# A change to a kernel

A Trainium2 kernel in raw Bass. Each change is traced through the code before it is run; then its result is given, and at the end why.

## The inputs

From the reference program:

~~~python
kernel_name = 'mk_vit_tower_d1_tok_img1024_r4_00c221'
~~~

The reference program's inputs, by name, type and shape:

~~~text
x: float32 [64, 3, 84, 84]
L0_tok_pixel_masks: float32 [4, 1, 168, 168]
L0_tok_conv_w: float32 [256, 3, 14, 14]
L0_tok_class_emb: float32 [256]
L0_tok_la_ln_q_g: float32 [256]
L0_tok_la_ln_q_b: float32 [256]
L0_tok_la_wq: float32 [256, 256]
L0_tok_la_ln_kv_g: float32 [256]
L0_tok_la_ln_kv_b: float32 [256]
L0_tok_la_wkv: float32 [256, 512]
L0_tok_la_proj_w: float32 [256, 256]
L0_tok_la_proj_b: float32 [256]
L0_tok_ga_ln_q_g: float32 [256]
L0_tok_ga_ln_q_b: float32 [256]
L0_tok_ga_wq: float32 [256, 256]
L0_tok_ga_ln_kv_g: float32 [256]
L0_tok_ga_ln_kv_b: float32 [256]
L0_tok_ga_wkv: float32 [256, 512]
L0_tok_ga_proj_w: float32 [256, 256]
L0_tok_ga_proj_b: float32 [256]
L0_tok_mod_w: float32 [256, 256]
L0_tok_mod_b: float32 [256]
L0_attn_Wq: float32 [2, 256, 256]
L0_attn_Wk: float32 [2, 256, 256]
L0_attn_Wv: float32 [2, 256, 256]
L0_attn_Wb: float32 [2, 256, 8]
L0_attn_Wo: float32 [2, 256, 256]
L0_attn_onorm_w: float32 [2, 32]
L0_attn_norm1_w: float32 [2, 256]
L0_attn_norm2_w: float32 [2, 256]
L0_attn_Wg: float32 [2, 256, 1408]
L0_attn_Wd: float32 [2, 704, 256]
L0_attn_final_norm_w: float32 [256]
L0_ffn_w_gate: float32 [704, 256]
L0_ffn_w_up: float32 [704, 256]
L0_ffn_w_down: float32 [256, 704]
~~~

## The kernel

This version passes the check below. Parts that the changes do not touch are left out, as marked.

~~~python
from contextlib import ExitStack
import concourse.bass as bass
from concourse import mybir
ALU = mybir.AluOpType
ACT = mybir.ActivationFunctionType
AX = mybir.AxisListType
F32 = mybir.dt.float32
I32 = mybir.dt.int32
P = 128
C = 256
CH = C // P
H = 8
DH = C // H
HP = P // DH
IMGS = 64
SLOTS = 5
NT = IMGS * SLOTS
NW = 4 * IMGS
NP_ = 9
KC, KP = 5, 118
GRP = 3 * P
LAYERS = 2
INTER = 704
FC = 6
HALVES = 2
NG = 20
PJ = 5
NB = NG // 2
EPS_LN, EPS_RMS = 1e-5, 1e-6
SCALE = C ** -0.5
(V_CLS, V_LQG, V_LQB, V_LKG, V_LKB, V_LPB, V_GQG, V_GQB, V_GKG, V_GKB, V_GPB, V_MB, V_N1, V_N2, V_FW,
 V_ON) = (0, 2, 4, 6, 8, 10, 12, 14, 16, 18, 20, 22, 24, 28, 32, 34)
NVEC = 36
T_KV, T_Q, T_PR, T_GQ, T_GKV, T_GP, T_MOD = 0, 1024, 1536, 2048, 2560, 3584, 4096
NTW = 4608
L_Q, L_K, L_VB, L_B, L_O, L_G, L_D = 0, 512, 1024, 1552, 1568, 2080, 4896
NLW = 6432
K_ID, K_BLK, K_AP, K_IC, K_LV = 0, 128, 256, 384, 416
NK = 576
LEVELS = 5
NBW = INTER // 16
ROUND_HALF, ROUND_ONE, ROUND_TWO = 1.5 * 2 ** 22, 1.5 * 2 ** 23, 1.5 * 2 ** 24
TIE_DOWN = 1.0 - 2.0 ** -22
def build(nc, xp, cw_d, vec_d, wt_d, wl_d, wf_d, cst_d, out):
    ctx = ExitStack()
    with ctx:
        def sb(name, shape, dt=F32):
            return ctx.enter_context(nc.sbuf_tensor(name, shape, dt))
# ... lines 49 to 136 left out
        ps = ctx.enter_context(nc.psum_tensor("ps", [P, 8, 512], F32))
        def bank32(b, r):
            return ps[r, b, 0:NT].rearrange("p (g n) -> p g n", n=32)
        def both(x, q):
            return x[32 * q:32 * q + 32, :, :].rearrange("p (a g) n -> p a (g n)", a=2)
# ... lines 142 to 147 left out
        def tw(at):
            return wt[:, at:at + 512].rearrange("p (c n) -> p c n", c=CH)
        def lw(at, n=C, c=CH):
            return wl[:, at:at + c * n].rearrange("p (c n) -> p c n", c=c)
# ... lines 152 to 161 left out
        EACH = {
            "lwa": 16, "lwb": 16, "x": 4, "n_sq": 2, "n_ms": 2, "n_rs": 4, "h": 4, "k_mm": 1, "q2_mm": 1, "bt_mm": 1,
            "v_mm": 1, "silu": 10, "ss_mm": 2, "rkq": 4, "kq": 5, "wbx": 1, "ap_mm": 3, "ap": 3, "y_mm": 2 * LEVELS, "y": 2 * (LEVELS - 1),
            "z_mm": 2 * (LEVELS - 1), "t": 4 * LEVELS, "u1_mm": 2, "u1": 1, "u1_two": 1, "r_mm": 2, "b2": 2, "u2_mm": 2, "u2": 1, "u2_two": 1,
            "o_mm": 1, "osq": 1, "oss": 1, "ors": 2, "on": 1, "o_t": 1, "oT": 3, "wo_mm": 2, "up_mm": FC, "sg": FC,
            "act": FC, "dn_mm": 2,
        }
        S = {n: ctx.enter_context(nc.semaphore("s_" + n)) for n in (*once.split(), *EACH)}
        s_x = [ctx.enter_context(nc.semaphore(f"s_patches{g}")) for g in range(6)]
        s_dq = ctx.enter_context(nc.semaphore("s_quant_step"))
        blk_ = ctx.enter_context(nc.Block())
        def load_layer(sp, l, what):
            if what == 0:
                sp.dma_start(wl[:, 0:L_G], wl_d[l, :, 0:L_G]).then_inc(S["lwa"], 16)
            else:
                sp.dma_start(wl[:, L_G:NLW], wl_d[l, :, L_G:NLW]).then_inc(S["lwb"], 16)
# ... lines 178 to 234 left out
        def rsqrt(act_, out_, in_, sem, eps, scale=1.0, k=None, layer=None):
            nc.scalar.activation(out_, in_, ACT.Ln, bias=eps, scale=scale).then_inc(S[sem], 1)
            act_.wait_ge(S[sem], k if layer is None else EACH[sem] * layer + k)
            nc.scalar.activation(out_, out_, ACT.Exp, scale=-0.5).then_inc(S[sem], 1)
# ... lines 239 to 241 left out
            def square_group(g):
                if g == 3:
                    act_.wait_ge(S["stat_mm"], 1)
                for c in range(CH):
                    act_.wait_ge(S["copied"], 2 * g + c + 1)
                    nc.scalar.activation(sq[:, c, g % 3 * GRP:(g % 3 + 1) * GRP], pecT[:, c, g * GRP:(g + 1) * GRP],
                                         ACT.Square).then_inc(S["squared"], 1)
# ... lines 249 to 258 left out
            def red_sq(hf):
                if hf:
                    act_.wait_ge(S["var_mm"], hf)
                act_.wait_ge(S["centered"], hf + 1)
                nc.scalar.activation(redq[:, :, :], redc[:, :, :], ACT.Square).then_inc(S["csq"], 1)
            def red_rs(hf):
                act_.wait_ge(S["var_mm"], hf + 1)
                if hf:
                    act_.wait_ge(S["lnq"], 4 * hf)
                rsqrt(act_, rsr[:, :], ps[:, 5, 128:256], "rstd", EPS_LN, k=2 * hf + 1)
            def q_copy(hf):
                act_.wait_ge(S["q_mm"], hf + 1)
                nc.scalar.copy(q_sb[:, hf, :], ps[:, 5, 256:512]).then_inc(S["q"], 1)
            def rk_half(hf):
                act_.wait_ge(S["stat_mm"], hf + 1)
                rsqrt(act_, rk[:, hf, :], ps[:, 7 - hf, 0:NP_], "rk", EPS_LN, k=2 * hf + 1)
            def keep_v(un):
                hf, uu = divmod(un, 5)
                n = min(2, NP_ - 2 * uu)
                act_.wait_ge(S["kv_mm"], un + 1)
                nc.scalar.copy(v_sb[:, hf, 2 * uu:2 * uu + n, :],
                               ps[:, 2 + un % 2, 0:n * C].rearrange("p (n c) -> p n c", n=n)
                               ).then_inc(S["v_kept"], 1)
# ... lines 282 to 326 left out
            def norm(l, half):
                act_.wait_ge(S["x"], EACH["x"] * l + 2 + 2 * half)
                nc.scalar.activation(sqx[:, :, :], xT[:, :, :], ACT.Square).then_inc(S["n_sq"], 1)
                act_.wait_ge(S["n_ms"], EACH["n_ms"] * l + half + 1)
                rsqrt(act_, rs[:, :], ps[:, 0, 0:NT], "n_rs", EPS_RMS, k=2 * half + 1, layer=l)
# ... lines 332 to 416 left out
        def _(dve):
            v = nc.vector
            steps = [0]
            def step(ins):
                steps[0] += 1
                ins.then_inc(s_dq, 1)
                dve.wait_ge(s_dq, steps[0])
# ... lines 424 to 428 left out
                def each(x):
                    return x.unsqueeze(2).broadcast_to([p, nb, 16])
# ... lines 431 to 455 left out
            def copy_group(g):
                for c in range(CH):
                    i = 2 * g + c
                    dve.wait_ge(S["conv"], i + 1)
                    v.tensor_copy(pecT[:, c, g * GRP:(g + 1) * GRP], ps[:, i % 4, 0:GRP]).then_inc(S["copied"], 1)
# ... lines 461 to 488 left out
            def red_a(hf):
                cols = slice(hf * P, (hf + 1) * P)
                dve.wait_ge(S["red_mm"], hf + 1)
                v.tensor_scalar(redT[:, :, cols], ps[:, 4, 0:C].rearrange("p (c n) -> p c n", c=2), 1.0 / NP_, None,
                                ALU.mult).then_inc(S["red"], 1)
            def red_b(hf):
                cols = slice(hf * P, (hf + 1) * P)
                dve.wait_ge(S["mean_mm"], hf + 1)
                dve.wait_ge(S["red"], hf + 1)
                v.tensor_tensor(redc[:, :, :], redT[:, :, cols],
                                ps[:, 5, 0:P].unsqueeze(1).broadcast_to([P, CH, P]), ALU.subtract
                                ).then_inc(S["centered"], 1)
            def red_c(hf):
                dve.wait_ge(S["rstd"], 2 * hf + 2)
                dve.wait_ge(S["centered"], hf + 1)
                if hf:
                    dve.wait_ge(S["q_mm"], hf)
                for c in range(CH):
                    v.scalar_tensor_tensor(lnq[:, c, :], redc[:, c, :], vec[:, V_LQG + c:V_LQG + c + 1], rsr[:, :],
                                           ALU.mult, ALU.mult).then_inc(S["lnq"], 1)
                dve.wait_ge(S["lnq"], 4 * hf + 2)
                for c in range(CH):
                    v.tensor_scalar(lnq[:, c, :], lnq[:, c, :], vec[:, V_LQB + c:V_LQB + c + 1], None,
                                    ALU.add).then_inc(S["lnq"], 1)
            ku = [0]
            def k_signal(ins):
                ku[0] += 1
                ins.then_inc(S["k_used"], 1)
            def scores_bias(hf):
                dve.wait_ge(S["q"], hf + 1)
                dve.wait_ge(S["kvb"], 1)
                if ku[0]:
                    dve.wait_ge(S["k_used"], ku[0])
                else:
                    dve.wait_ge(S["u"], 3)
                k_signal(v.tensor_tensor(prod[:, 0, :], q_sb[:, hf, :], kvb[:, 0:C], ALU.mult))
                dve.wait_ge(S["k_used"], ku[0])
                k_signal(v.tensor_reduce(qkb[:, hf, :], prod[:, 0, :].rearrange("p (h d) -> p h d", h=H), AX.X,
                                         ALU.add))
            def scores(un):
                hf, uu = divmod(un, 5)
                n = min(2, NP_ - 2 * uu)
                dve.wait_ge(S["kv_mm"], un + 1)
                dve.wait_ge(S["k_used"], ku[0])
                v.tensor_tensor(prod[:, 0:n, :], ps[:, un % 2, 0:n * C].rearrange("p (n c) -> p n c", n=n),
                                q_sb[:, hf, :].unsqueeze(1).broadcast_to([P, n, C]), ALU.mult
                                ).then_inc(S["k_used"], 1)
                ku[0] += 1
                dve.wait_ge(S["k_used"], ku[0])
                k_signal(v.tensor_reduce(sc[:, hf, 2 * uu:2 * uu + n, :].rearrange("p n h -> p (n h)"),
                                         prod[:, 0:n, :].rearrange("p n (h d) -> p (n h) d", h=H), AX.X, ALU.add))
            def softmax_a(hf):
                def nh(x):
                    return x.unsqueeze(1).broadcast_to([P, NP_, H])
# ... lines 543 to 555 left out
                def nh(x):
                    return x.unsqueeze(1).broadcast_to([P, NP_, H])
# ... lines 558 to 581 left out
            def local(hf):
                dve.wait_ge(S["aggr_t"], hf + 1)
                if hf:
                    dve.wait_ge(S["proj_mm"], hf)
                v.tensor_copy(aggT[:, :, :], ps[:, 4, 0:C].rearrange("p (c n) -> p c n", c=2)).then_inc(S["aggT"], 1)
                dve.wait_ge(S["proj_mm"], hf + 1)
                cols = slice(hf * P, (hf + 1) * P)
                for c in range(CH):
                    v.scalar_tensor_tensor(locT[:, c, cols], ps[:, 5, c * P:(c + 1) * P],
                                           vec[:, V_LPB + c:V_LPB + c + 1], redT[:, c, cols], ALU.add, ALU.add
                                           ).then_inc(S["loc"], 1)
# ... lines 593 to 679 left out
            def normed(l, half, at):
                dve.wait_ge(S["n_rs"], EACH["n_rs"] * l + 2 * half + 2)
                dve.wait_ge(S["x"], EACH["x"] * l + 2 + 2 * half)
                for c in range(CH):
                    w = vec[:, at + 2 * l + c:at + 2 * l + c + 1]
                    v.scalar_tensor_tensor(hT[:, c, :], xT[:, c, :], w, rs[:, :], ALU.mult, ALU.mult
                                           ).then_inc(S["h"], 1)
            def layer(l):
# ... lines 688 to 699 left out
                for i, (pj, n) in enumerate(((0, 2), (2, 2), (4, 1))):
                    b = 4 * (i % 2)
                    dve.wait_ge(S["ap_mm"], EACH["ap_mm"] * l + i + 1)
                    v.tensor_tensor(apm[:, 4 * pj:4 * (pj + n), :].rearrange("p (j h) n -> p h j n", h=HP),
                                    ps[:, b:b + 4, 0:n * P].rearrange("p h (j n) -> p h j n", j=n),
                                    map_.unsqueeze(1).unsqueeze(1).broadcast_to([P, HP, n, P]), ALU.mult
                                    ).then_inc(S["ap"], 1)
                dve.wait_ge(S["kq"], EACH["kq"] * l + 5)
                for lev in range(LEVELS):
# ... lines 709 to 794 left out
        def _(pe):
            mm = nc.tensor.matmul
            def norm_sum(out_, src, weights):
                for c in range(CH):
                    last = mm(out_, weights, src[:, c], start=(c == 0), stop=(c == CH - 1))
                return last
            def conv(g):
                pe.wait_ge(s_x[g], 16)
                for c in range(CH):
                    i = 2 * g + c
                    if i >= 4:
                        pe.wait_ge(S["copied"], i - 3)
                    for k in range(KC):
                        last = mm(ps[:, i % 4, 0:GRP], cwc[:, k, c * P:(c + 1) * P], xg[:, g, k, :],
                                  start=(k == 0), stop=(k == KC - 1))
                    last.then_inc(S["conv"], 1)
            def red(hf):
                pe.wait_ge(S["xsum"], 8 * hf + 8)
                if hf:
                    pe.wait_ge(S["red"], hf)
                for c in range(CH):
                    for k in range(KC):
                        last = mm(ps[:, 4, c * P:(c + 1) * P], cw[:, k, c * P:(c + 1) * P], xs[:, hf, k, :],
                                  start=(k == 0), stop=(k == KC - 1))
                last.then_inc(S["red_mm"], 1)
            def red_mean(hf):
                pe.wait_ge(S["red"], hf + 1)
                if hf:
                    pe.wait_ge(S["q"], hf)
                norm_sum(ps[:, 5, 0:P], redT[:, :, hf * P:(hf + 1) * P], ones[:, :]).then_inc(S["mean_mm"], 1)
            def red_var(hf):
                pe.wait_ge(S["csq"], hf + 1)
                norm_sum(ps[:, 5, P:2 * P], redq[:, :, :], ones[:, :]).then_inc(S["var_mm"], 1)
            def query(hf):
                pe.wait_ge(S["lnq"], 4 * hf + 4)
                for c in range(CH):
                    last = mm(ps[:, 5, C:2 * C], lnq[:, c, :], tw(T_Q)[:, c, :], start=(c == 0), stop=(c == CH - 1))
                last.then_inc(S["q_mm"], 1)
            def stat(hf):
                pe.wait_ge(S["squared"], 6 * hf + 6)
                for t in range(NP_):
                    for c in range(CH):
                        last = mm(ps[:, 7 - hf, t:t + 1], sq[:, c, t * P:(t + 1) * P], ones[:, 0:1],
                                  start=(c == 0), stop=(c == CH - 1))
                last.then_inc(S["stat_mm"], 1)
            def kv(un):
                hf, uu = divmod(un, 5)
                n = min(2, NP_ - 2 * uu)
                if un >= 2:
                    pe.wait_ge(S["k_used"], K_AT[un - 2])
                    pe.wait_ge(S["v_kept"], un - 1)
                for w in range(2):
                    for t in range(n):
                        i = NP_ * hf + 2 * uu + t
                        for c in range(CH):
                            last = mm(ps[:, 2 * w + un % 2, t * C:(t + 1) * C], pecT[:, c, i * P:(i + 1) * P],
                                      wkvg[:, c, w * C:(w + 1) * C], start=(c == 0), stop=(c == CH - 1))
                last.then_inc(S["kv_mm"], 1)
            K_AT = [2 + 2 * (un + 1) + (4 if un >= 5 else 0) for un in range(10)]
            pe.wait_ge(S["cwc"], 3)
            conv(0)
            pe.wait_ge(S["ones"], 1)
            pe.wait_ge(S["vecs"], 16)
            norm_sum(ps[:, 7, 0:1], vec[:, V_CLS:V_CLS + 2].unsqueeze(2), ones[:, :]).then_inc(S["cls_mm"], 1)
            conv(1)
            pe.wait_ge(S["cls_v"], 1)
            norm_sum(ps[:, 7, 8:9], clsv[:, 2:4].unsqueeze(2), ones[:, :]).then_inc(S["cls_mm"], 1)
            pe.wait_ge(S["tokw"], 16)
            for c in range(CH):
                last = mm(ps[:, 6, :], vec[:, V_LKB + c:V_LKB + c + 1].broadcast_to([P, P]), wkv[:, c, :],
                          start=(c == 0), stop=(c == CH - 1))
            last.then_inc(S["kvb_mm"], 1)
            conv(2)
            pe.wait_ge(S["cls_n"], 3)
            pe.wait_ge(S["kvb"], 1)
            for c in range(CH):
                last = mm(ps[:, 6, 0:C], clsv[:, 6 + c:7 + c].broadcast_to([P, P]), tw(T_GQ)[:, c, :],
                          start=(c == 0), stop=(c == CH - 1))
            last.then_inc(S["gq_mm"], 1)
            conv(3)
            pe.wait_ge(S["cls_v"], 3)
            pe.wait_ge(S["cls_c"], 1)
            stat(0)
            red(0)
            red_mean(0)
            conv(4)
            red_var(0)
            conv(5)
            query(0)
            red(1)
            pe.wait_ge(S["wkvg"], 2)
            pe.wait_ge(S["copied"], 12)
            kv(0)
            red_mean(1)
            kv(1)
            red_var(1)
            kv(2)
            query(1)
            pe.wait_ge(S["u"], 2)
            stat(1)
            for un in range(3, 8):
                kv(un)
            def to_channels(hf):
                pe.wait_ge(S["agg"], 2 * hf + 2)
                if hf:
                    pe.wait_ge(S["aggT"], hf)
                else:
                    pe.wait_ge(S["red"], 2)
                for c in range(CH):
                    last = nc.tensor.transpose(ps[:, 4, c * P:(c + 1) * P], agg[:, c * P:(c + 1) * P], ident)
                last.then_inc(S["aggr_t"], 1)
            def project(hf):
                pe.wait_ge(S["aggT"], hf + 1)
                if hf:
                    pe.wait_ge(S["loc"], 2 * hf)
                else:
                    pe.wait_ge(S["q"], 2)
                for j in range(CH):
                    for c in range(CH):
                        last = mm(ps[:, 5, j * P:(j + 1) * P], tw(T_PR)[:, c, j * P:(j + 1) * P], aggT[:, c, :],
                                  start=(c == 0), stop=(c == CH - 1))
                last.then_inc(S["proj_mm"], 1)
            to_channels(0)
            kv(8)
            project(0)
            kv(9)
            to_channels(1)
            project(1)
            pe.wait_ge(S["loc"], 4)
            pe.wait_ge(S["k_used"], K_AT[8])
            norm_sum(ps[:, 0, 0:NW], locT[:, :, :], ones[:, :]).then_inc(S["ga_mean"], 1)
            pe.wait_ge(S["k_used"], K_AT[9])
            pe.wait_ge(S["v_kept"], 10)
            pe.wait_ge(S["ga_sq"], 1)
            norm_sum(ps[:, 1, 0:NW], lga2[:, :, :], ones[:, :]).then_inc(S["ga_var"], 1)
            pe.wait_ge(S["rk"], 4)
            for j in range(CH):
                for c in range(CH):
                    last = mm(ps[:, 6, j * NW:(j + 1) * NW], tw(T_MOD)[:, c, j * P:(j + 1) * P], locT[:, c, :],
                              start=(c == 0), stop=(c == CH - 1))
            last.then_inc(S["mod_mm"], 1)
            pe.wait_ge(S["ga_n"], 4)
            pe.wait_ge(S["u"], 4)
            for j in range(CH):
                for c in range(CH):
                    last = mm(ps[:, 2, j * NW:(j + 1) * NW],
                              ux[:, c, HP * j:HP * (j + 1), :].rearrange("p h d -> p (h d)"), lga[:, c, :],
                              start=(c == 0), stop=(c == CH - 1))
            last.then_inc(S["ga_s"], 1)
            for j in range(CH):
                for c in range(CH):
                    last = mm(ps[:, 3, j * NW:(j + 1) * NW], gwkv[:, c, C + j * P:C + (j + 1) * P], lga[:, c, :],
                              start=(c == 0), stop=(c == CH - 1))
            last.then_inc(S["ga_gv"], 1)
            pe.wait_ge(S["wq"], 6)
            pe.wait_ge(S["aggT"], 2)
            pe.wait_ge(S["loc"], 4)
            for i in range(9):
                b = 4 + i % 2
                if i >= 2:
                    pe.wait_ge(S["wqT"], i - 1)
                if i < 6:
                    for k in range(min(4, 22 - 4 * i)):
                        r, c = 2 * i + k // 2, k % 2
                        last = nc.tensor.transpose(ps[:, b, k * P:(k + 1) * P], wf[:, r * C + c * P:r * C + c * P + P],
                                                   ident)
                else:
                    for k in range(4):
                        kk, nn = 2 * (i - 6) + k // 2, k % 2
                        at = 4 * INTER + nn * INTER + kk * P
                        w = min(P, INTER - kk * P)
                        last = nc.tensor.transpose(ps[0:w, b, k * P:(k + 1) * P], wf[:, at:at + w], ident)
                last.then_inc(S["wq_t"], 1)
            pe.wait_ge(S["ga_agg"], 3)
            for j in range(CH):
                for c in range(CH):
                    last = mm(ps[:, 7, j * IMGS:(j + 1) * IMGS], tw(T_GP)[:, c, j * P:(j + 1) * P], gag[:, c, :],
                              start=(c == 0), stop=(c == CH - 1))
            last.then_inc(S["ga_proj"], 1)
            pe.wait_ge(S["h0"], 4)
            norm_sum(ps[:, 0, 0:NT], hT0[:, :, :], ones[:, :]).then_inc(S["x_mean"], 1)
            pe.wait_ge(S["x_sq"], 1)
            norm_sum(ps[:, 1, 0:NT], sqx[:, :, :], ones[:, :]).then_inc(S["x_var"], 1)
            pe.wait_ge(S["wqT"], 10)
            pe.wait_ge(S["x_rs"], 1)
            def norm(l, half):
                pe.wait_ge(S["n_sq"], EACH["n_sq"] * l + half + 1)
                norm_sum(ps[:, 0, 0:NT], sqx[:, :, :], ones[:, :]).then_inc(S["n_ms"], 1)
            def keep_clock(bank, n):
                for _ in range(n):
                    mm(ps[:, bank, 0:NT], ones[:, :], cst[:, 0:NT], start=True, stop=True)
            def project_to(bank, w, j):
                for c in range(CH):
                    last = mm(ps[:, bank, 0:NT], w(c, j), hT[:, c, :], start=(c == 0), stop=(c == CH - 1))
                return last
            def layer(l):
                pe.wait_ge(S["lwa"], 16 * l + 16)
                pe.wait_ge(S["consts"], 16)
                if l:
                    pe.wait_ge(S["x"], EACH["x"] * l + 2)
                norm(l, 0)
                pe.wait_ge(S["x"], EACH["x"] * l + 2)
                keep_clock(7, 4)
                pe.wait_ge(S["h"], EACH["h"] * l + 2)
                for at, b, name in ((L_K, 1, "k_mm"), (L_Q, 3, "q2_mm")):
                    for j in range(CH):
                        last = project_to(b + j, lambda c, j: lw(at)[:, c, j * P:(j + 1) * P], j)
                    last.then_inc(S[name], 1)
                pe.wait_ge(S["wbx"], EACH["wbx"] * l + 1)
                for j in range(CH):
                    last = project_to(5 + j, lambda c, j: wbx[:, c, HP * j:HP * (j + 1), :].rearrange(
                        "p h d -> p (h d)"), j)
                last.then_inc(S["bt_mm"], 1)
                pe.wait_ge(S["n_rs"], EACH["n_rs"] * l + 2)
                for bank, at, p in ((7, 0, 0), (0, 0, 1)):
                    for c in range(CH):
                        last = mm(ps[:, bank, at:at + 264], hT[:, c, P * p:P * p + P],
                                  wvb[:, c].rearrange("p j n -> p (j n)"), start=(c == 0), stop=(c == CH - 1))
                for a in range(2):
                    for c in range(CH):
                        last = mm(ps[64 * a:64 * a + 64, 7, 264:396], hT[:, c, NW:NT], wvb[:, c, a, :],
                                  start=(c == 0), stop=(c == CH - 1))
                last.then_inc(S["v_mm"], 1)
                for a in range(2):
                    pe.wait_ge(S["silu"], EACH["silu"] * l + a + 3)
                    for j in range(CH):
                        last = mm(ps[:, 1 + 2 * a + j, 0:NT], blk, kqsq[:, a, j, :], start=True, stop=True)
                    last.then_inc(S["ss_mm"], 1)
                pe.wait_ge(S["silu"], EACH["silu"] * l + 5)
                keep_clock(5, 8)
                pe.wait_ge(S["kq"], EACH["kq"] * l + 4)
                pe.wait_ge(S["silu"], EACH["silu"] * l + 10)
                for pj in range(PJ):
                    if pj == 4:
                        pe.wait_ge(S["ap"], EACH["ap"] * l + 1)
                    for a in range(2):
                        sq_, j = (2 * (pj // 2) + a, pj % 2) if pj < 4 else (4, a)
                        for h in range(HP):
                            r = slice(DH * h, DH * h + DH)
                            at = slice(IMGS * sq_, IMGS * sq_ + IMGS)
                            last = mm(ps[64 * a:64 * a + 64, 4 * (pj // 2 % 2) + h, P * (pj % 2):P * (pj % 2) + P],
                                      kh[r, j, at], kbq[r, :, j, at], start=True, stop=True)
                    if pj != 0 and pj != 2:
                        last.then_inc(S["ap_mm"], 1)
                pe.wait_ge(S["ap"], EACH["ap"] * l + 3)
                pe.wait_ge(S["kq"], EACH["kq"] * l + 5)
                for lev in range(LEVELS):
                    for b in range(2):
                        if lev:
                            pe.wait_ge(S["t"], EACH["t"] * l + 2 * (2 * (lev - 1) + b + 1))
                        for k in range(NB):
                            for q in range(4):
                                r = slice(32 * q, 32 * q + 32)
                                own = slice(32 * (q % 2), 32 * (q % 2) + 32)
                                last = mm(ps[r, b, 32 * k:32 * k + 32], apm[r, NB * b + k, own],
                                          tc_[r, NB * b + k, :] if lev else ic[r, :], start=True, stop=True)
                        last.then_inc(S["y_mm"], 1)
                    for b in range(2):
                        if lev:
                            pe.wait_ge(S["y"], EACH["y"] * l + 2 * (lev - 1) + b + 1)
                            for k in range(NB):
                                for q in range(4):
                                    r = slice(32 * q, 32 * q + 32)
                                    last = mm(ps[r, 2 + b, 32 * k:32 * k + 32], ttc[r, NB * b + k, :],
                                              yc[r, NB * b + k, :], start=True, stop=True)
                            last.then_inc(S["z_mm"], 1)
                def solve(q, rhs):
                    r = slice(32 * q, 32 * q + 32)
                    for g in range(NG):
                        last = mm(ps[r, 4 + g // NB, 32 * (g % NB):32 * (g % NB) + 32], ttc[r, g, :], rhs[r, g, :],
                                  start=True, stop=True)
                    return last
                pe.wait_ge(S["t"], EACH["t"] * l + 4 * LEVELS)
                for a in range(2):
                    solve(2 * a, bv).then_inc(S["u1_mm"], 1)
                for a in range(2):
                    pe.wait_ge(S["u1_two" if a else "u1"], l + 1)
                    for g in range(NG):
                        last = mm(ps[64 * a + 32:64 * a + 64, 6 + g // NB, 32 * (g % NB):32 * (g % NB) + 32],
                                  apm[64 * a:64 * a + 32, g, 32:64], uc[64 * a:64 * a + 32, g, :],
                                  start=True, stop=True)
                    last.then_inc(S["r_mm"], 1)
                for a in range(2):
                    pe.wait_ge(S["b2"], EACH["b2"] * l + a + 1)
                    solve(2 * a + 1, bv).then_inc(S["u2_mm"], 1)
                pe.wait_ge(S["b2"], EACH["b2"] * l + 2)
                for a in range(2):
                    pe.wait_ge(S["u2_two" if a else "u2"], l + 1)
                    r = slice(64 * a, 64 * a + 64)
                    for g in range(NG):
                        last = mm(ps[r, 6 + g // NB, 32 * (g % NB):32 * (g % NB) + 32], apm[r, g, 64:P], uc[r, g, :],
                                  start=True, stop=True)
                last.then_inc(S["o_mm"], 1)
                pe.wait_ge(S["on"], EACH["on"] * l + 1)
                for pj in range(PJ):
                    o_ = ps[:, 1, P * pj:P * pj + P] if pj < 4 else ps[:, 2, 0:P]
                    last = nc.tensor.transpose(o_, osb[:, 4 * pj:4 * pj + 4, :].rearrange("p g n -> p (g n)"), ident)
                last.then_inc(S["o_t"], 1)
                pe.wait_ge(S["oT"], EACH["oT"] * l + 3)
                for j in range(CH):
                    for c in range(CH):
                        last = mm(ps[:, 3 + j, 0:NT], lw(L_O)[:, c, j * P:(j + 1) * P], oT[:, c, :],
                                  start=(c == 0), stop=(c == CH - 1))
                    last.then_inc(S["wo_mm"], 1)
                norm(l, 1)
                pe.wait_ge(S["lwb"], 16 * l + 16)
                pe.wait_ge(S["h"], EACH["h"] * l + 4)
                pe.wait_ge(S["n_rs"], EACH["n_rs"] * l + 3)
                for i in range(FC):
                    if i >= 3:
                        pe.wait_ge(S["act"], EACH["act"] * l + i - 2)
                    if i < FC - 1:
                        project_to(i % 3, lambda c, j: wg[:, c, i * P:(i + 1) * P], 0)
                        last = project_to(3 + i % 3, lambda c, j: wg[:, c, 640 + i * P:640 + (i + 1) * P], 0)
                    else:
                        last = project_to(i % 3, lambda c, j: wg[:, c, 1280:1408], 0)
                    last.then_inc(S["up_mm"], 1)
                pe.wait_ge(S["on"], EACH["on"] * l + 1)
                pe.wait_ge(S["zeros"], 2)
                for j in range(CH):
                    for i in range(FC):
                        if j == 0:
                            pe.wait_ge(S["act"], EACH["act"] * l + i + 1)
                        last = mm(ps[:, 6 + j, 0:NT], wd[:, i, j * P:(j + 1) * P], act[:, i, :],
                                  start=(i == 0), stop=(i == FC - 1))
                    last.then_inc(S["dn_mm"], 1)
            for l in range(LAYERS):
                layer(l)
            pe.wait_ge(S["fin_sq"], 1)
            norm_sum(ps[:, 0, 0:NT], sqx[:, :, :], ones[:, :]).then_inc(S["fin_ms"], 1)
            pe.wait_ge(S["fin_y"], 3)
            for p in range(3):
                n = P if p < 2 else 64
                for c in range(CH):
                    o_ = ps[:, 1, C * p + c * P:C * p + (c + 1) * P] if p < 2 else ps[0:64, 2, c * P:(c + 1) * P]
                    last = nc.tensor.transpose(o_, hT0[:, c, P * p:P * p + n], ident)
            last.then_inc(S["h1_t"], 1)
            pe.wait_ge(S["xq"], 1)
            for p in range(3):
                n = P if p < 2 else 64
                for c in range(CH):
                    o_ = ps[:, 3, C * p + c * P:C * p + (c + 1) * P] if p < 2 else ps[:, 4, 64 * c:64 * c + 64]
                    last = nc.tensor.transpose(o_, xn[0:n, p, c * P:(c + 1) * P], ident[0:n, 0:n])
            last.then_inc(S["xq_t"], 1)
            pe.wait_ge(S["xqT"], 2)
            pe.wait_ge(S["h1"], 2)
            for p in range(3):
                n = P if p < 2 else 64
                if p == 2:
                    pe.wait_ge(S["hh"], 1)
                b = 4 * (p % 2)
                for w in range(4):
                    for c in range(CH):
                        last = mm(ps[0:n, b + w, 0:352], xqT[:, c, P * p:P * p + n],
                                  wguT[:, c, 352 * w:352 * w + 352], start=(c == 0), stop=(c == CH - 1))
                last.then_inc(S["gu_mm"], 1)
            pe.wait_ge(S["hh"], 3)
            for p in range(3):
                n = P if p < 2 else 64
                pe.wait_ge(S["hq"], p + 1)
                for k in range(FC):
                    w = min(P, INTER - k * P)
                    at = k * n
                    o_ = ps[0:w, 2 * p, at:at + n] if k < 4 else ps[0:w, 2 * p + 1, at - 4 * n:at - 3 * n]
                    last = nc.tensor.transpose(o_, hh[0:n, p, k * P:k * P + w], ident[0:n, 0:n])
                last.then_inc(S["hq_t"], 1)
                pe.wait_ge(S["hqT"], 3 * p + 3)
                if p == 2:
                    pe.wait_ge(S["outs"], 1)
                for k in range(FC):
                    w = min(P, INTER - k * P)
                    last = mm(ps[0:n, 6 + p % 2, 0:C], hqT[0:w, k, P * p:P * p + n], wdT[0:w, k, :],
                              start=(k == 0), stop=(k == FC - 1))
                last.then_inc(S["out_mm"], 1)
def constants():
    import numpy as np
    i = np.arange(P)
    s, t = i[:, None], i[None, :]
    c = np.zeros((P, NK), np.float32)
    c[:, K_ID:K_ID + P] = s == t
    c[:, K_BLK:K_BLK + P] = s // 32 == t // 32
    c[:, K_AP:K_AP + 64] = -1.0 * (s % 64 < t[:, 0:64])
    c[:, K_AP + 64:K_AP + P] = s % 64 <= t[:, 0:64]
    r, j = (i % 32)[:, None], np.arange(32)[None, :]
    c[:, K_IC:K_IC + 32] = r == j
    for lev in range(LEVELS):
        b = 1 << lev
        c[:, K_LV + 32 * lev:K_LV + 32 * lev + 32] = (r // (2 * b) == j // (2 * b)) & (r // b % 2 == 1) & (j // b % 2 == 0)
    return c
def kernel(**inputs):
    import numpy as np
    import concourse.bacc as bacc
    from concourse.bass_utils import run_bass_kernel_spmd
    def a(name):
        return np.asarray(inputs[name])
    def rows(w, chunks):
        return w.reshape(chunks, P, -1).transpose(1, 0, 2).reshape(P, -1)
    x = a("x").reshape(IMGS, 3, 2, 3, 14, 2, 3, 14).transpose(1, 4, 7, 2, 3, 6, 5, 0).reshape(588, 6, GRP)
    xp = np.zeros((KC * KP, 6, GRP), np.float32)
    xp[:588] = x
    xp = xp.reshape(KC, KP, 6, GRP).transpose(2, 1, 0, 3)
    cw = np.zeros((KC * KP, C), np.float32)
    cw[:588] = a("L0_tok_conv_w").reshape(C, 588).T
    cw = cw.reshape(KC, KP, C).transpose(1, 0, 2)
    def vector(w):
        return w.reshape(CH, P).T
    t = "L0_tok_"
    cols = [vector(a(t + n)) for n in ("class_emb", "la_ln_q_g", "la_ln_q_b", "la_ln_kv_g", "la_ln_kv_b", "la_proj_b",
                                       "ga_ln_q_g", "ga_ln_q_b", "ga_ln_kv_g", "ga_ln_kv_b", "ga_proj_b", "mod_b")]
    for n in ("norm1_w", "norm2_w"):
        cols += [vector(a("L0_attn_" + n)[l]) for l in range(LAYERS)]
    cols.append(vector(a("L0_attn_final_norm_w")))
    cols += [np.tile(a("L0_attn_onorm_w")[l], HP)[:, None] for l in range(LAYERS)]
    vec = np.concatenate(cols, 1)
    wt = np.concatenate([rows(a(t + n), CH) for n in ("la_wkv", "la_wq", "la_proj_w", "ga_wq", "ga_wkv", "ga_proj_w",
                                                      "mod_w")], 1)
    layers = []
    for l in range(LAYERS):
        wq, wk, wv, wb, wo, wg, wd = (a("L0_attn_" + n)[l] for n in ("Wq", "Wk", "Wv", "Wb", "Wo", "Wg", "Wd"))
        wvb = np.concatenate([wv[:, 0:P], wb[:, 0:4], wv[:, P:C], wb[:, 4:8]], 1)
        wg = np.concatenate([wg[:, 0:640], wg[:, 704:1344], wg[:, 640:704], wg[:, 1344:1408]], 1)
        wdp = np.concatenate([wd[0:640], np.zeros((64, C), np.float32), wd[640:704]], 0)
        layers.append(np.concatenate([rows(w, len(w) // P) for w in (wq, wk, wvb, wb, wo, wg, wdp)], 1))
    wl = np.stack(layers)
    f = "L0_ffn_"
    wf = np.concatenate([rows(np.concatenate([a(f + "w_gate"), a(f + "w_up")], 0), 11), rows(a(f + "w_down"), CH)], 1)
    arrays = {"in_patches": xp, "in_conv": cw, "in_vectors": vec, "in_tok": wt, "in_layers": wl, "in_ffn": wf,
              "in_constants": constants()}
    nc = bacc.Bacc("TRN2", target_bir_lowering=False, num_devices=1)
    args = []
    for name, arr in arrays.items():
        arrays[name] = np.ascontiguousarray(arr)
        args.append(nc.dram_tensor(name, arr.shape, F32, kind="ExternalInput").ap())
    out = nc.dram_tensor("out", (IMGS, SLOTS, C), F32, kind="ExternalOutput").ap()
    build(nc, *args, out)
    r = run_bass_kernel_spmd(nc, [arrays], core_ids=[0])
    return r.results[0]["out"]
~~~

## The check

Each version is built for the chip and then run in the instruction-level simulator with its race detector on. The run must end, and the outputs must be finite and agree with the reference within bounds. A version can fail by a data race, a semaphore race, a deadlock, NaN or inf, wrong values, a read of memory that it has not written, or a refusal by the build. The simulator fills memory that was never written with NaN and refuses most reads of bytes that still belong to an earlier tile.

## Change 1, to the kernel above

~~~diff
--- before.py
+++ after.py
@@ -1036,6 +1036,7 @@
                                       kh[r, j, at], kbq[r, :, j, at], start=True, stop=True)
                     if pj != 0 and pj != 2:
                         last.then_inc(S["ap_mm"], 1)
+                keep_clock(6, 6)
                 pe.wait_ge(S["ap"], EACH["ap"] * l + 3)
                 pe.wait_ge(S["kq"], EACH["kq"] * l + 5)
                 for lev in range(LEVELS):
@@ -1049,6 +1050,7 @@
                                 last = mm(ps[r, b, 32 * k:32 * k + 32], apm[r, NB * b + k, own],
                                           tc_[r, NB * b + k, :] if lev else ic[r, :], start=True, stop=True)
                         last.then_inc(S["y_mm"], 1)
+                        keep_clock(6, 2)
                     for b in range(2):
                         if lev:
                             pe.wait_ge(S["y"], EACH["y"] * l + 2 * (lev - 1) + b + 1)
@@ -1058,6 +1060,7 @@
                                     last = mm(ps[r, 2 + b, 32 * k:32 * k + 32], ttc[r, NB * b + k, :],
                                               yc[r, NB * b + k, :], start=True, stop=True)
                             last.then_inc(S["z_mm"], 1)
+                            keep_clock(6, 2)
                 def solve(q, rhs):
                     r = slice(32 * q, 32 * q + 32)
                     for g in range(NG):
~~~

### Trace

1. Hunks, in the diff's order:
- Hunk 1 adds `keep_clock(6, 6)` after the `for pj in range(PJ)` loop and ahead of `pe.wait_ge(S["ap"], EACH["ap"] * l + 3)`. It touches PSUM bank 6, columns 0:320, all 128 partitions, and reads `ones` and `cst`.
- Hunk 2 adds `keep_clock(6, 2)` after each `y_mm` increment, inside both the `lev` and `b` loops. Same bank.
- Hunk 3 adds `keep_clock(6, 2)` after each `z_mm` increment, under `if lev`. Same bank.
No semaphore, shape or tile is added.

2. Operands of the added matmul: `mm(ps[:, bank, 0:NT], ones[:, :], cst[:, 0:NT], start=True, stop=True)`. NT = 64*5 = 320 fp32, or 1280 bytes, inside one 2 KiB bank. `cst` has 576 columns by `NK`, and the layer waits `S["consts"]` >= 16 at its top. `ones` was waited for by `pe.wait_ge(S["ones"], 1)`. The same helper with the same operands already runs as `keep_clock(7, 4)`. Operand legality and first writes close on those waits.

3. Increments: does a helper call change which instruction carries `ap_mm`, `y_mm` or `z_mm`? In each hunk `last.then_inc(...)` precedes the call, and `keep_clock` neither returns nor assigns `last`. Counts stay at 3 per layer for `ap_mm`, 10 for `y_mm` and 8 for `z_mm`. No wait changes its meaning, so deadlock from counting is excluded.

4. Hunk 1: who owns bank 6 at that point? The loop writes `4 * (pj // 2 % 2) + h`.
- pj = 0, 1: banks 0..3, columns 0:128 and 128:256; `ap_mm` becomes 3l+1 at pj = 1.
- pj = 2, 3: banks 4..7; h = 2 writes bank 6, columns 0:256; `ap_mm` becomes 3l+2 at pj = 3.
- pj = 4: banks 0..3 again, after `pe.wait_ge(S["ap"], EACH["ap"] * l + 1)`; `ap_mm` becomes 3l+3.
So bank 6 holds scores for pj = 2 and 3 when the loop ends.

5. Who reads them? On the vector queue, i = 1 has `b = 4 * (i % 2)` = 4 and n = 2, waits `ap_mm` >= 3l+2, and reads `ps[:, b:b + 4, 0:n * P]`: banks 4..7, columns 0:256. It increments `ap` to 3l+2 on completion. The read covers all of bank 6 columns 0:256 on all partitions.

6. Does anything make the added matmuls wait for that read? The last tensor-queue wait before them is the pj = 4 wait, `ap` >= 3l+1, met by i = 0 alone. The next, `ap` >= 3l+3, stands after the added line. The earlier waits `kq` >= 5l+4 and `silu` >= 10l+10 precede the `ap_mm` increments, so they cannot order a read that itself waits for `ap_mm`. In layer 0: `ap` reaches 1, PE issues the eight pj = 4 matmuls and then six writes to bank 6; the vector engine, having just finished i = 0, begins i = 1 over banks 4..7. The two are unordered and close together in time. The suspicion stands: a write-after-read on bank 6, also a same-bank, same-quadrant access by two engines, which the Trainium skill's PSUM page says the hardware does not arbitrate.

7. Would the values hide it? The matmul overwrites with sums of `cst` columns, not with the scores, so a lost ordering also spoils `apm` groups 8 to 15 for h = 2. No ordering is supplied by the data, and it is not equal.

8. Hunk 2: `keep_clock(6, 2)` runs after `ap` >= 3l+3, so the i = 1 read is complete. The level matmuls write banks 0 and 1 and the `z` ones banks 2 and 3. Their printed targets do not include bank 6. First trip lev = 0, b = 0; last lev = 4, b = 1: same. The vector lines of the levels are left out, so any reader of bank 6 there is not seen, but nothing in the printed PE code fills bank 6 for one.

9. Hunk 3: lev = 1..4, same bank, same reasoning. The next real write to bank 6 is the `r_mm` loop, `6 + g // NB`, with `start=True` on the same queue. The Trainium skill's TensorE page says matmuls start and end in program order, so the later write lands last. `start=True` also resets the accumulate bits for its own output; no open accumulation group in bank 6 spans the levels.

10. Weighing: hunks 2 and 3 close on the `ap` >= 3l+3 wait and queue order. Hunk 1 sits one line ahead of that wait and overwrites bank 6 while the i = 1 multiply may still be reading it. The missing order exists in layer 0 on any schedule, ahead of any comparison of outputs. Wrong values would be a later consequence. The forecast is a data race on PSUM bank 6 between the added tensor write and the vector read.

Verdict before the run: it fails with a data race (chance of passing: 3 in 100).

### Result

The version failed with a data race.

~~~text
PsumBankConflict: PSUM bank conflict (core 0): PE WRITE(ps) and the earlier DVE READ(ps) both use PSUM bank 6, partitions 0-31, and nothing orders them: the earlier instruction is DVE instruction #200 and engine PE is only synchronized with DVE instructions through #199.
Prior Instruction I-878 : DVE TensorTensor wait:S[s_ap_mm]>=2 out=[dt.float32@big_set+1024:[[11520, 128], [128, 4], [512, 2], [1, 128]]] in=[dt.float32@ps_set+2048:[[4096, 128], [512, 4], [1, 256]], dt.float32@cst_set+256:[[576, 128], [0, 4], [0, 2], [1, 128]]] op=AluOpType.mult  update:S[s_ap]++1
Current Instruction I-1679 :  PE Matmult out=[dt.float32@ps_set+3072:[[4096, 128], [1, 320]]] in=[dt.float32@cst_set:[[576, 128], [1, 320]], dt.float32@ones_set:[[128, 128], [1, 128]]] start_tensor_calc=True stop_tensor_calc=True tile_size=(128, 128) tile_position=(0, 0) 
~~~

## Trying a fix

Step 6 found this. DVE instruction #200 (I-878) is the i = 1 multiply, waiting `s_ap_mm` >= 2 over banks 4..7; PE's I-1679, from `keep_clock(6, 6)`, is ordered only through #199. The repair needs `ap` >= 3l+2, which still leaves it running beside i = 2.

~~~diff
--- before.py
+++ after.py
@@ -1037,4 +1037,5 @@
                     if pj != 0 and pj != 2:
                         last.then_inc(S["ap_mm"], 1)
+                pe.wait_ge(S["ap"], EACH["ap"] * l + 2)
                 keep_clock(6, 6)
                 pe.wait_ge(S["ap"], EACH["ap"] * l + 3)
~~~

`ap` reaches 3l+2 when the i = 1 read of bank 6 completes, and i = 2 reads only banks 0..3. All `ap_mm` increments precede the new wait on PE, so no cycle arises, and no count changes. The level calls follow `ap` >= 3l+3. The remaining risk is a left-out reader of bank 6 during the levels, unlikely because no printed PE line fills that bank for one. Chance of passing: 94 in 100.

The patched version passed the check.

With the wait on `ap` >= 3l+2 the simulator reports no conflict; the version was not run on a chip. This cures the fault, since the count waited for is the one that the i = 1 multiply raises on completion. All three hunks keep their filler counts. Given up is any overlap of the six fillers with i = 1. No run tested hunks 2 and 3 alone.

## Why change 1 failed

The deciding rule comes from the check's message and from the Trainium skill's PSUM page: two engines on one bank and quadrant need ordering. That page states that the hardware does not arbitrate, raises `PSUM_COLLISION` and mostly returns wrong data to the reader. A chip would be harmed if a filler wrote bank 6 during the i = 1 read of it, or before that read, which would then take the filler's sums for scores; no chip run shows it here.

Before the change, the next printed write to bank 6 was the `r_mm` loop, which stands behind `pe.wait_ge(S["ap"], EACH["ap"] * l + 3)`.

The trace in hindsight. The forecast was right, and by the real cause. Steps 5 and 6 decided it. Recounted: 320 columns, 1280 bytes, `ap_mm` 3, `y_mm` 10 and `z_mm` 8 are correct. In step 7, the groups for h = 2 within 8 to 15 are 10 and 14, by the `(j h)` order of the output. Step 9 is too narrow where it says that `start=True` resets the bits for its own output: the reset covers the whole 2 KiB bank on the quadrants that the matmul writes. Its conclusion holds, because no group is open in bank 6 there.

Step 8 rested on left-out vector lines of the levels and said so. The result settles the suspicion of step 6 as far as the conflict goes; the spoiled values of step 7 were not observed. The patched version keeps bank 6 in the levels and passes, which supports steps 8 and 9 under the simulator only.

To carry over. When filler matmuls are added that write a PSUM bank, find every access by another engine to that bank in the quadrants written, and check that each is ordered against the fillers. For an earlier access, a wait before the fillers on the tensor queue must be one that is met only once that access has completed, by its own increment or by one ordered after it. A later access must wait for the fillers in the same way.
